# A change to a kernel

A Trainium2 kernel in raw Bass. Each change is traced through the code before it is run; then its result is given, and at the end why.

## The inputs

From the reference program:

~~~python
kernel_name = 'mk_gnn_resnorm_d2_gnn_r8_a703b8'
~~~

The reference program's inputs, by name, type and shape:

~~~text
x: float32 [6250, 160]
src: int32 [200000]
dst: int32 [200000]
edge_attr_16: float32 [200000, 16]
edge_attr_32: float32 [200000, 32]
edge_attr_4: float32 [200000, 4]
node_vec1: float32 [6250, 1]
L0_gnn_W1: float32 [64, 8, 64]
L0_gnn_W2: float32 [32, 8, 64]
L0_gnn_W3: float32 [64, 8, 32]
L0_gnn_W4: float32 [32, 8, 32]
L0_gnn_Wm: float32 [160, 160]
L0_gnn_bm: float32 [160]
L0_gnn_Wu: float32 [320, 160]
L0_gnn_bu: float32 [160]
L1_gnn_Wfc1: float32 [16, 64]
L1_gnn_Wfc2: float32 [64, 192]
L1_gnn_Wsc0: float32 [64, 64]
L1_gnn_Wsc1: float32 [32, 32]
L1_gnn_Wl1_0: float32 [64, 64]
L1_gnn_Wl1_1: float32 [32, 32]
L1_gnn_Wl2_s: float32 [96, 64]
L1_gnn_Wl2_v: float32 [96, 32]
L1_gnn_Wa: float32 [96, 1]
~~~

## The kernel

This version passes the check below. Parts that the changes do not touch are left out, as marked.

~~~python
import concourse.bass as bass
from concourse import mybir
from contextlib import ExitStack
import numpy as np
fp32 = mybir.dt.float32
bf16 = mybir.dt.bfloat16
i32 = mybir.dt.int32
ALU = mybir.AluOpType
ACT = mybir.ActivationFunctionType
AX = mybir.AxisListType
# ... lines 11 to 17 stand in the diff
NODE_TILES = 50
# ... lines 19 to 31 stand in the diff
    pass
def alloc_rank(ctx, nc, g, banks):
    R = Rank()
    def sb(n, s, d=fp32):
        return ctx.enter_context(nc.sbuf_tensor(f"{g.name}_{n}", s, d))
    def sem(n):
# ... lines 38 to 60 stand in the diff
    R.s_onehot_ready = sem("onehot_ready")
    R.s_onehot_counted = sem("onehot_counted")
    R.s_counted = sem("counted")
    R.s_sums_ready = sem("sums_ready")
    R.s_sums_done = sem("sums_done")
    R.s_hi_t_ps = sem("hi_t_ps")
    R.s_hi_t_ready = sem("hi_t_ready")
    R.s_eq_ps = sem("eq_ps")
    R.s_earlier_ready = sem("earlier_ready")
    R.s_hist_ps = sem("hist_ps")
    R.s_count_ready = sem("count_ready")
    R.s_rank_ps = sem("rank_ps")
    R.s_rank_read = sem("rank_read")
    R.s_dve = sem("dve")
    R.s_tables_ready = sem("tables_ready")
    R.s_tables_out = sem("tables_out")
    R.s_rows_in = sem("rows_in")
# ... lines 78 to 84 stand in the diff
        ins.then_inc(R.s_dve, 1)
# ... lines 86 to 101 stand in the diff
        for par in range(2):
            dve.wait_ge(R.s_onehot_counted, t * 2 + par - 1)
# ... lines 104 to 258 stand in the diff
    out = {
# ... lines 260 to 274 stand in the diff
class Scatter:
    def __init__(self, ctx, nc, s_begun, name, width, in_order=False):
        self.name, self.width = name, width
        self.stage = ctx.enter_context(nc.sbuf_tensor(f"{name}_stage", [P, 2, WIDE if in_order else CHUNK, width], fp32))
        self.place = ctx.enter_context(nc.sbuf_tensor(f"{name}_place", [P, 2, CHUNK], i32))
        self.s_in = [ctx.enter_context(nc.semaphore(f"{name}_in{r}")) for r in range(2)]
        self.s_stored = [ctx.enter_context(nc.semaphore(f"{name}_stored{r}")) for r in range(2)] if in_order else None
        self.s_out = [ctx.enter_context(nc.semaphore(f"{name}_out{r}")) for r in range(2)]
        self.s_begun = s_begun
        self.s_staged = ctx.enter_context(nc.semaphore(f"{name}_staged"))
def load_attributes(engine, S, parts, t, r, size=CHUNK):
    for dram, at in parts:
        engine.dma_start(S.stage[:, r, 0:size, at:at + dram.shape[2]], dram[:, bass.ds((t * 2 + r) * size, size), :]).then_inc(S.s_in[r], 16)
def load_all_attributes(sp, S, parts):
    for r in range(2):
        load_attributes(sp, S, parts, 0, r)
    with sp.Fori(1, CHUNKS // 2) as t:
        for r in range(2):
            sp.wait_ge(S.s_out[r], t * (16 * CHUNK))
            load_attributes(sp, S, parts, t, r)
def scatter_records(nc, pool, S, n_parts, src, dst, R, out):
    def chunk(t, r, first):
# ... lines 297 to 303 stand in the diff
        nc.gpsimd.tensor_copy(S.stage[:, r, 0:CHUNK, S.width - 1].bitcast(i32), dst[:, at]).then_inc(S.s_staged, 1)
        nc.gpsimd.tensor_copy(S.place[:, r, :], R.pos_f[:, at]).then_inc(S.s_staged, 1)
        pool.wait_ge(S.s_in[r], (t + 1) * (16 * n_parts))
        pool.wait_ge(S.s_staged, c * 3 + 3)
        pool.sem_inc(S.s_begun, 1)
        for j in range(CHUNK):
            nc.gpsimd.indirect_dma_start(out=out, out_offset=bass.IndirectOffsetOnAxis(ap=S.place[:, r, j:j + 1], axis=0),
# ... lines 311 to 316 left out
    for r in range(2):
        pool.wait_ge(S.s_out[r], 16 * CHUNK * (CHUNKS // 2))
def store_records(nc, act, S, parts, src, dst, out):
    rows = out.rearrange("(p j) w -> p j w", p=P)
    def chunk(t, r):
        c = t * 2 + r
        at = bass.ds(c * WIDE, WIDE)
        act.wait_ge(S.s_in[r], (t + 1) * (16 * len(parts)))
        act.sem_inc(S.s_begun, 1)
        nc.scalar.copy(S.stage[:, r, :, S.width - 2].bitcast(i32), src[:, at]).then_inc(S.s_staged, 1)
        nc.scalar.copy(S.stage[:, r, :, S.width - 1].bitcast(i32), dst[:, at]).then_inc(S.s_staged, 1)
# ... lines 328 to 332 left out
    last = WIDES // 2 - 1
# ... lines 334 to 348 left out
def gnn_kernel(nc, A, out, scratch):
    D0 = 160
    NS, NV = 64, 32
    VG = 4
    G0, G1 = A["groupings"]
# ... lines 354 to 359 left out
    WIN = P
    rec0, rec1, f_tab, base_tab = scratch["rec0"], scratch["rec1"], scratch["f"], scratch["base"]
    outer = ExitStack()
    with outer:
# ... lines 364 to 367 left out
        def sem_in(ctx, stage=""):
            return lambda n: ctx.enter_context(nc.semaphore(stage + n))
        sb = sb_in(outer)
        rounds_i = sb("rounds", [1, 2], i32)
        def rounds_of(engine, which):
            return engine.value_load(rounds_i[0:1, which:which + 1], min_val=(G0, G1)[which].buckets // ROUND, max_val=(ROUNDS0, ROUNDS1)[which])
        s_begun = sem_in(outer)("begun")
        ident = sb("ident", [P, P])
        ident16 = sb("ident16", [P, P], bf16)
        iota = sb("iota", [P, P])
        with ExitStack() as ctx:
# ... lines 379 to 395 stand in the diff
                    for tile, dram in consts:
                        sp.dma_start(tile[:], dram).then_inc(s_const, 16)
                @block.vector
# ... lines 399 to 405 stand in the diff
            S1 = Scatter(ctx, nc, s_begun, "edges1", REC1, in_order=True)
            parts0 = [(A["edge_attr_32"], 0)]
            parts1 = [(A["edge_attr_16"], 0), (A["edge_attr_4"], 16)]
            def edges_out_of_order(engine):
                engine.wait_ge(s_order, 1)
# ... lines 411 to 418 stand in the diff
            n_falls = sb("n_falls", [P, 1])
            one = sb("one", [P, 1])
            s_falls, s_falls_ps = sem("s_falls"), sem("s_falls_ps")
            with nc.Block() as block:
                @block.sync
                def _(sp):
                    sp.dma_start(dst[:, :], A["dst"]).then_inc(s_dst, 16)
                    sp.dma_start(next_dst[:, :], A["next_dst"]).then_inc(s_next, 16)
                    sp.dma_start(src[:, :], A["src"]).then_inc(s_src, 16)
# ... lines 428 to 431 left out
                def _(dve):
                    nc.vector.memset(one[:, :], 1.0).then_inc(s_falls, 1)
                    dve.wait_ge(s_dst, 16)
                    dve.wait_ge(s_next, 16)
                    nc.vector.tensor_tensor(falls[:, :], dst[:, :], next_dst[:, :], ALU.is_gt).then_inc(s_falls, 1)
                    dve.wait_ge(s_falls, 2)
                    nc.vector.tensor_reduce(n_falls[:, :], falls[:, :], AX.X, ALU.add).then_inc(s_falls, 1)
# ... lines 439 to 455 stand in the diff
                        store_records(nc, act, S1, parts1, src, dst, rec1)
                @block.gpsimd
                def _(pool):
                    pool.wait_ge(s_src, 16)
                    pool.wait_ge(s_dst, 16)
                    scatter_records(nc, pool, S0, 1, src, dst, R0, rec0)
                    with pool.If(edges_out_of_order(pool) > 0):
                        scatter_records(nc, pool, S1, 2, src, dst, R1, rec1)
        sb = sb_in(outer)
# ... lines 465 to 469 left out
        with ExitStack() as ctx:
            sb, ps, sem = sb_in(ctx, "z_"), ps_in(ctx, "z_"), sem_in(ctx, "z_")
# ... lines 472 to 479 left out
            vis_start = sb("vis_start", [1, P * G0.cols], i32)
# ... lines 481 to 483 left out
            picked = sb("picked", [P, BATCHES0, BATCH0])
# ... lines 485 to 489 left out
            onehot = sb("onehot", [P, 2, BATCH0, 8])
# ... lines 491 to 495 left out
            ones = sb("ones", [P, 1])
# ... lines 497 to 501 left out
            s_zero, s_w, s_prep, s_dve = (sem(n) for n in ("zero", "w", "prep", "dve"))
# ... lines 503 to 513 left out
            tab = scratch["tables0"]
            FREE = {"z": RING, "za": 2, "zb": 2, "o_ps": 2, "o": 1, "win": 1, "acc": 2}
            def load_records(engine, visits, t, i):
                n = t * RING + i
# ... lines 518 to 524 stand in the diff
                def _(sp):
                    rounds = rounds_of(sp, 0)
                    sp.dma_start(vis_start[:, :], tab["start"].rearrange("(o v) -> o v", o=1)).then_inc(s_tab, 16)
                    sp.dma_start(first_node[:, :], tab["bucket"][0:G0.visits].rearrange("(o v) -> o v", o=1).broadcast_to([P, G0.visits])).then_inc(s_tab, 16)
                    sp.dma_start(spread[:, :], A["spread0"]).then_inc(s_tab, 16)
                    sp.dma_start(in_bucket[:, :], A["in_bucket0"]).then_inc(s_tab, 16)
# ... lines 531 to 546 left out
                    sp.dma_start(factor[:, :], A["factor0"]).then_inc(s_w, 16)
# ... lines 548 to 554 left out
                def _(pool):
                    rounds = rounds_of(pool, 0)
                    for tile in (w_es, w_ex, w_ey, w_ez, w_nz):
                        nc.gpsimd.memset(tile[:], 0.0).then_inc(s_zero, 1)
                    def group(t, i):
# ... lines 560 to 563 left out
                        for v in range(VG):
                            nc.gpsimd.indirect_dma_start(out=xg[:, i, v, :], out_offset=None, in_=A["x"],
                                                         in_offset=bass.IndirectOffsetOnAxis(ap=rec[:, i, v, REC0 - 1:REC0].bitcast(i32), axis=0)).then_inc(s_xg[i // 2], 16)
# ... lines 567 to 571 left out
                def _(dve):
                    rounds = rounds_of(dve, 0)
                    done = [0]
                    def link(ins):
                        done[0] += 1
                        ins.then_inc(s_dve, 1)
                        dve.wait_ge(s_dve, done[0])
# ... lines 579 to 590 left out
                    def products(t, h, g):
# ... lines 592 to 596 left out
                        nc.vector.tensor_tensor(rel[:, g % 2, :], rec[:, i, :, REC0 - 2].bitcast(i32), first_node[:, bass.ds(n * VG, VG)], ALU.subtract).then_inc(s_dve, 1)
# ... lines 598 to 605 left out
                    def add_window(k):
                        node = dve.value_load(win_i[0:1, bass.ds(k, 1)], min_val=0, max_val=NODE_ROWS - WIN)
# ... lines 608 to 644 left out
                def _(act):
                    rounds = rounds_of(act, 0)
# ... lines 647 to 680 left out
                def _(pe):
                    rounds = rounds_of(pe, 0)
                    def sums(t, h, g):
# ... lines 684 to 740 left out
        with ExitStack() as ctx:
            sb, ps, sem = sb_in(ctx, "n_"), ps_in(ctx, "n_"), sem_in(ctx, "n_")
# ... lines 743 to 769 left out
            ps_t = [ps(f"ps_t{r}", [P, 512]) for r in range(2)]
            ps_f = [ps(f"ps_f{r}", [P, 512]) for r in range(2)]
            ps_s = [ps(f"ps_s{r}", [P, 512]) for r in range(2)]
# ... lines 773 to 979 left out
        with ExitStack() as ctx:
            sb, ps, sem = sb_in(ctx, "e_"), ps_in(ctx, "e_"), sem_in(ctx, "e_")
            AHEAD = 4
            RING = AHEAD * GPB1
            PAIRS = BATCH1 // 2
            wfc1 = sb("wfc1", [P, PAIRS, P])
            wfc2 = sb("wfc2", [P, 2, 192])
            vis_start = sb("vis_start", [1, P * G1.cols], i32)
            first_node = sb("first_node", [P, G1.visits])
            same = sb("same", [P, G1.visits])
# ... lines 990 to 992 left out
            onehot = sb("onehot", [P, AHEAD, BATCH1, 4, 32], bf16)
# ... lines 994 to 999 left out
            ones = sb("ones", [P, 1], bf16)
            ps_t = ps("ps_t", [P, 512])
            ps_h = ps("ps_h", [P, PAIRS, P])
            ps_w = ps("ps_w", [P, GPB1, 2, 2, 256])
            ps_m = ps("ps_m", [P, 2, 512])
            s_zero, s_w, s_prep, s_dve = (sem(n) for n in ("zero", "w", "prep", "dve"))
# ... lines 1006 to 1019 left out
            def load_records(engine, visits, t, h, first):
# ... lines 1021 to 1026 left out
                for v in visits:
                    row = engine.value_load(vis_start[0:1, bass.ds(k * BATCH1 + v, 1)], min_val=0, max_val=N_EDGES)
                    engine.dma_start(rec[:, h, v, :], rec1[bass.ds(row, P), :]).then_inc(s_rec[h], 16)
            with nc.Block() as block:
                @block.sync
                def _(sp):
                    rounds = rounds_of(sp, 1)
# ... lines 1034 to 1048 left out
                def _(pool):
                    rounds = rounds_of(pool, 1)
# ... lines 1051 to 1068 left out
                def _(dve):
                    rounds = rounds_of(dve, 1)
# ... lines 1071 to 1079 left out
                    def onehots(t, h, first=False):
                        k = t * AHEAD + h
                        if not first:
                            dve.wait_ge(s_m, (k - AHEAD + 1) * PAIRS)
                        dve.wait_ge(s_rec[h], (t + 1) * LOADED)
                        rows = rec[:, h, :, :]
                        nc.vector.tensor_tensor(rel[:, h % 2, :], rows[:, :, REC1 - 1].bitcast(i32), first_node[:, bass.ds(k * BATCH1, BATCH1)], ALU.subtract).then_inc(s_dve, 1)
                        dve.wait_ge(s_dve, k * 2 + 1)
                        oh = onehot[:, h, :, 3, :]
                        nc.vector.tensor_tensor(oh, iota[:, 0:32].unsqueeze(1).broadcast_to([P, BATCH1, 32]),
                                                rel[:, h % 2, :].unsqueeze(2).broadcast_to([P, BATCH1, 32]), ALU.is_equal).then_inc(s_dve, 1)
                        dve.wait_ge(s_dve, k * 2 + 2)
                        nc.vector.tensor_tensor(onehot_sh[:, h, :, :, :], oh.unsqueeze(2).broadcast_to([P, BATCH1, 4, 32]),
                                                rows[:, :, 16:20].unsqueeze(3).broadcast_to([P, BATCH1, 4, 32]), ALU.mult).then_inc(s_oh, 1)
# ... lines 1094 to 1151 left out
                def _(act):
                    rounds = rounds_of(act, 1)
# ... lines 1154 to 1204 left out
                def _(pe):
                    rounds = rounds_of(pe, 1)
# ... lines 1207 to 1273 left out
        with ExitStack() as ctx:
            sb, ps, sem = sb_in(ctx, "f_"), ps_in(ctx, "f_"), sem_in(ctx, "f_")
# ... lines 1276 to 1283 left out
            AHEAD = 4
# ... lines 1285 to 1287 left out
            base = sb("base", [P, 2, D0])
            count = sb("count", [P, 2, 4])
# ... lines 1290 to 1301 left out
            s_last = sem("last")
# ... lines 1303 to 1308 left out
            def load_sums(engine, half):
                def load(t, h, first):
# ... lines 1311 to 1314 left out
                    for b in (2 * half, 2 * half + 1):
                        row = engine.value_load(last_i[0:1, bass.ds(i * 4 + b, 1)], min_val=0, max_val=G1.visits - 1)
# ... lines 1317 to 1324 left out
            with nc.Block() as block:
# ... lines 1326 to 1394 left out
                def _(act):
# ... lines 1396 to 1404 left out
                    def load_base(i, r, first=False):
                        if not first:
                            act.wait_ge(s_y, i - 1)
                        act.dma_start(base[:, r, :], base_tab[bass.ds(i * P, P), :]).then_inc(s_base[r], 16)
                    def store(i, r):
                        act.wait_ge(s_x2, i + 1)
                        act.dma_start(out[bass.ds(i * P, P), :], x2[:, r, :]).then_inc(s_out[r], 16)
# ... lines 1412 to 1465 left out
def _vectors_by_component(n):
    import numpy as np
    return np.concatenate([np.arange(64), 64 + 3 * np.arange(n)[None, :].repeat(3, 0).reshape(3, n).ravel() + np.repeat(np.arange(3), n)])
def kernel(**inputs):
    import numpy as np
# ... lines 1471 to 1477 stand in the diff
        return np.concatenate([v, np.full((rows - v.shape[0],) + v.shape[1:], value, v.dtype)])
    x = np.ascontiguousarray(pad(a["x"][:, cols], NODE_ROWS))
    z_cols, x_cols, y_cols = (8 + 3 * np.arange(8) + c for c in (2, 0, 1))
    edge_cols = np.concatenate([z_cols, np.arange(8), x_cols, y_cols])
    Wu = a["L0_gnn_Wu"]
    arrays = {
        "src": pad(a["src"], SLOTS, PAD_NODE).reshape(P, TILES),
        "dst": pad(a["dst"], SLOTS, PAD_NODE).reshape(P, TILES),
# ... lines 1486 to 1515 left out
    arrays["factor2"] = f2.astype(np.float32)
    nc = bacc.Bacc("TRN2", target_bir_lowering=False, num_devices=1)
    f32, int32 = my.dt.float32, my.dt.int32
    A, given = {"groupings": (G0, G1)}, {}
    for n, v in arrays.items():
        v = np.ascontiguousarray(v)
        given["in_" + n] = v
        A[n] = nc.dram_tensor("in_" + n, v.shape, my.dt.from_np(v.dtype), kind="ExternalInput").ap()
# ... lines 1524 to 1530 stand in the diff
    out = nc.dram_tensor("out", (NODE_ROWS, 160), f32, kind="ExternalOutput").ap()
    gnn_kernel(nc, A, out, S)
    r = run_bass_kernel_spmd(nc, [given], core_ids=[0])
    got = r.results[0]["out"]
    back = np.empty(160, np.int64)
    back[cols] = np.arange(160)
    return np.ascontiguousarray(got[:N_NODES][:, back])
~~~

## The check

Each version is built for the chip and then run in the instruction-level simulator with its race detector on. The run must end, and the outputs must be finite and agree with the reference within bounds. A version can fail by a data race, a semaphore race, a deadlock, NaN or inf, wrong values, a read of memory that it has not written, or a refusal by the build. The simulator fills memory that was never written with NaN and refuses most reads of bytes that still belong to an earlier tile. The race detector takes semaphore waits and drains, with what follows from them, as order. Queue order serves between TensorE's matmuls and transposes, except in the row-tile case below; on another engine it does not order a compute instruction's write after an earlier compute instruction's read, whatever the distance. It also counts as data races, when nothing orders them, two engines on one PSUM bank and 32-partition quadrant, reads included; two matmuls from different row tiles of one tiling mode into one bank and quadrant; and two Pool instructions in which different Q7 cores both read or both write the same 16 partitions, the cores being counted from each operand's start partition. A wait on an engine's compute instruction covers its earlier compute instructions. Most reads of SBUF or PSUM bytes last written under another tensor's name are refused, padding included.

## Change 1, to the kernel above

~~~diff
--- before.py
+++ after.py
@@ -11,7 +11,8 @@
 P = 128
 N_NODES = 6250
 N_EDGES = 200000
-GROUPS = 16
+GROUPS = 8
+Q = GROUPS // 4
 TILES = 1568
 STEPS = TILES // GROUPS
 SLOTS = P * TILES
@@ -19,13 +20,18 @@
 NODE_ROWS = NODE_TILES * P
 PAD_NODE = NODE_ROWS - 1
 ROUND = 32
-DIGIT = 32
+HI, LO = 32, 64
+LO_BITS = 6
+SPAN = 8
 class Grouping:
-    def __init__(self, name, shift):
-        self.name, self.shift = name, shift
+    def __init__(self, name, shift, by_tile):
+        self.name, self.shift, self.by_tile = name, shift, by_tile
         self.width = 1 << shift
         self.buckets = -(-N_NODES // self.width)
-        most = self.buckets + N_EDGES // P
+        self.step = SPAN // self.width
+        self.tiles = -(-N_EDGES // P)
+        self.tile_cols = -(-(self.tiles + ROUND) // P)
+        most = self.tiles + self.buckets // self.step if by_tile else self.buckets + N_EDGES // P
         self.visits = -(-most // ROUND) * ROUND
         self.cols = -(-self.visits // P)
 class Rank:
@@ -38,23 +44,29 @@
         return ctx.enter_context(nc.semaphore(f"{g.name}_{n}"))
     R.digit_i = sb("digit_i", [P, TILES], i32)
     R.digits = sb("digits", [P, 2, TILES], bf16)
-    R.onehot = sb("onehot", [P, 2, 2, GROUPS, DIGIT], bf16)
-    R.hi_t = sb("hi_t", [P, 4, P], bf16)
-    R.hi_t32 = sb("hi_t32", [P, 4, P])
+    R.onehot_hi = sb("onehot_hi", [P, 2, GROUPS, HI], bf16)
+    R.onehot_lo = sb("onehot_lo", [P, 2, GROUPS, LO], bf16)
+    R.hi_t = sb("hi_t", [P, Q, P], bf16)
+    R.hi_t32 = sb("hi_t32", [P, Q, P])
     R.earlier = sb("earlier", [P, GROUPS, P], bf16)
-    R.count = sb("count", [P, 4, 4, DIGIT])
-    R.fresh = sb("fresh", [P, 4, 4, DIGIT])
-    R.by_group = sb("by_group", [P, 4, DIGIT])
-    R.picked = sb("picked", [P, GROUPS, DIGIT])
+    R.count = sb("count", [P, Q, 4, LO])
+    R.fresh = sb("fresh", [P, Q, 4, LO])
+    R.by_group = sb("by_group", [P, Q, LO])
+    R.picked = sb("picked", [P, GROUPS, LO])
     R.pos_f = sb("pos_f", [P, TILES])
-    R.small = sb("small", [P, 16, DIGIT])
-    R.small_i = sb("small_i", [P, 2, DIGIT], i32)
-    R.vb_row = sb("vb_row", [P, g.buckets + 1])
+    R.small = sb("small", [P, 16, LO])
+    R.small_i = sb("small_i", [P, 2, LO], i32)
+    row = P * g.tile_cols if g.by_tile else g.buckets
+    R.vb_row = sb("vb_row", [P, row + 1])
     R.s_row = sb("s_row", [P, g.buckets])
-    R.ds_row = sb("ds_row", [P, g.buckets])
-    R.mask = sb("mask", [P, g.buckets])
-    R.junk = sb("junk", [P, g.buckets])
-    R.ones = sb("ones", [P, max(g.buckets, DIGIT)])
+    R.ds_row = sb("ds_row", [P, row])
+    R.mask = sb("mask", [P, row])
+    R.junk = sb("junk", [P, row])
+    R.ones = sb("ones", [P, row])
+    if g.by_tile:
+        R.tile_last = sb("tile_last", [P, g.tile_cols])
+        R.last_row = sb("last_row", [P, row + 1])
+        R.steps_i = sb("steps_i", [P, row], i32)
     R.vtab = sb("vtab", [P, 4, g.cols])
     R.vtab_i = sb("vtab_i", [P, g.cols], i32)
     R.ps_t, R.ps_eq, R.ps_g, R.ps_h, R.ps_s = banks
@@ -78,7 +90,7 @@
     R.s_visits_ready = sem("visits_ready")
     R.s_visits_out = sem("visits_out")
     return R
-def rank_vector(nc, dve, g, R, C, node, s_node, rounds):
+def rank_vector(nc, dve, g, R, C, node, s_node, rounds, needed=None):
     done = [0]
     def link(ins):
         done[0] += 1
@@ -86,16 +98,18 @@
         dve.wait_ge(R.s_dve, done[0])
     link(nc.vector.memset(R.ones[:, :], 1.0))
     dve.wait_ge(s_node, 16)
-    link(nc.vector.tensor_scalar(R.digit_i[:, :], node[:, :], g.shift + 5, None, ALU.logical_shift_right))
+    link(nc.vector.tensor_scalar(R.digit_i[:, :], node[:, :], g.shift + LO_BITS, None, ALU.logical_shift_right))
     link(nc.vector.tensor_copy(R.digits[:, 0, :], R.digit_i[:, :]))
-    link(nc.vector.tensor_scalar(R.digit_i[:, :], node[:, :], g.shift, DIGIT - 1, ALU.logical_shift_right, ALU.bitwise_and))
+    link(nc.vector.tensor_scalar(R.digit_i[:, :], node[:, :], g.shift, LO - 1, ALU.logical_shift_right, ALU.bitwise_and))
     link(nc.vector.tensor_copy(R.digits[:, 1, :], R.digit_i[:, :]))
     def onehots(step, par):
-        return nc.vector.tensor_tensor(
-            R.onehot[:, par, :, :, :],
-            R.digits[:, :, bass.ds(step * GROUPS, GROUPS)].unsqueeze(3).broadcast_to([P, 2, GROUPS, DIGIT]),
-            C["iota"][:, 0:DIGIT].unsqueeze(1).unsqueeze(1).broadcast_to([P, 2, GROUPS, DIGIT]),
-            ALU.is_equal)
+        for d, (tile, size) in enumerate(((R.onehot_hi, HI), (R.onehot_lo, LO))):
+            last = nc.vector.tensor_tensor(
+                tile[:, par, :, :], R.digits[:, d, bass.ds(step * GROUPS, GROUPS)].unsqueeze(2).broadcast_to([P, GROUPS, size]),
+                C["iota"][:, 0:size].unsqueeze(1).broadcast_to([P, GROUPS, size]), ALU.is_equal)
+            if d == 0:
+                last.then_inc(R.s_onehot_ready, 1)
+        return last
     for par in range(2):
         onehots(par, par).then_inc(R.s_onehot_ready, 1)
     with dve.Fori(1, STEPS // 2) as t:
@@ -104,155 +118,228 @@
             onehots(t * 2 + par, par).then_inc(R.s_onehot_ready, 1)
     small = R.small
     dve.wait_ge(R.s_counted, 1)
-    own = C["own_group"].unsqueeze(1).broadcast_to([P, 4, 4, DIGIT])
+    own = C["own_group"].unsqueeze(1).broadcast_to([P, Q, 4, LO])
     link(nc.vector.tensor_tensor(R.fresh[:, :, :, :], R.ps_h[:, :, :, :], own, ALU.mult))
     link(nc.vector.tensor_reduce(R.by_group[:, :, :], R.fresh[:, :, :, :].rearrange("p q g l -> p q l g"), AX.X, ALU.add))
     nc.vector.tensor_reduce(small[:, 0, :], R.by_group[:, :, :].rearrange("p q l -> p l q"), AX.X, ALU.add).then_inc(R.s_sums_ready, 1)
     dve.wait_ge(R.s_sums_done, 1)
-    link(nc.vector.tensor_copy(small[:, 1:3, :], R.ps_s[:, 0:2 * DIGIT].rearrange("p (a l) -> p a l", l=DIGIT)))
-    link(nc.vector.tensor_tensor_scan(small[:, 3, :], R.ones[:, 0:DIGIT], small[:, 1, :], 0.0, ALU.mult, ALU.add))
+    link(nc.vector.tensor_copy(small[:, 1:3, :], R.ps_s[:, 0:2 * LO].rearrange("p (a l) -> p a l", l=LO)))
+    link(nc.vector.tensor_tensor_scan(small[:, 3, :], R.ones[:, 0:LO], small[:, 1, :], 0.0, ALU.mult, ALU.add))
     link(nc.vector.tensor_scalar(small[:, 4, :], small[:, 1, :], float(P - 1), None, ALU.add))
     link(nc.vector.tensor_copy(R.small_i[:, 0, :], small[:, 4, :]))
     link(nc.vector.tensor_scalar(R.small_i[:, 1, :], R.small_i[:, 0, :], 7, None, ALU.logical_shift_right))
     link(nc.vector.tensor_copy(small[:, 5, :], R.small_i[:, 1, :]))
     link(nc.vector.tensor_scalar(small[:, 6, :], small[:, 5, :], 1.0, None, ALU.max))
-    link(nc.vector.tensor_tensor_scan(small[:, 7, :], R.ones[:, 0:DIGIT], small[:, 6, :], 0.0, ALU.mult, ALU.add))
-    link(nc.vector.tensor_copy(small[:, 8, 0:1], small[:, 3, DIGIT - 1:DIGIT]))
-    nc.vector.tensor_copy(small[:, 8, 1:2], small[:, 7, DIGIT - 1:DIGIT]).then_inc(R.s_sums_ready, 1)
+    link(nc.vector.tensor_tensor_scan(small[:, 7, :], R.ones[:, 0:LO], small[:, 6, :], 0.0, ALU.mult, ALU.add))
+    link(nc.vector.tensor_copy(small[:, 8, 0:1], small[:, 3, LO - 1:LO]))
+    nc.vector.tensor_copy(small[:, 8, 1:2], small[:, 7, LO - 1:LO]).then_inc(R.s_sums_ready, 1)
     dve.wait_ge(R.s_sums_done, 2)
-    link(nc.vector.tensor_copy(small[:, 8, 2:4], R.ps_s[:, 2 * DIGIT:2 * DIGIT + 2]))
+    link(nc.vector.tensor_copy(small[:, 8, 2:4], R.ps_s[:, 2 * LO:2 * LO + 2]))
     link(nc.vector.tensor_tensor(small[:, 9, :], small[:, 3, :], small[:, 1, :], ALU.subtract))
     link(nc.vector.tensor_scalar(small[:, 9, :], small[:, 9, :], small[:, 8, 2:3], None, ALU.add))
     link(nc.vector.tensor_tensor(small[:, 10, :], small[:, 7, :], small[:, 6, :], ALU.subtract))
     link(nc.vector.tensor_scalar(small[:, 10, :], small[:, 10, :], small[:, 8, 3:4], None, ALU.add))
     nc.vector.scalar_tensor_tensor(small[:, 11, :], small[:, 10, :], -float(P), small[:, 9, :], ALU.mult, ALU.add).then_inc(R.s_tables_ready, 1)
     link(nc.vector.tensor_tensor(small[:, 13, :], small[:, 9, :], small[:, 2, :], ALU.add))
-    for q in range(4):
-        last = nc.vector.tensor_tensor(R.count[:, q, :, :], C["own_group"], small[:, 13, :].unsqueeze(1).broadcast_to([P, 4, DIGIT]), ALU.mult)
-        if q < 3:
+    for q in range(Q):
+        last = nc.vector.tensor_tensor(R.count[:, q, :, :], C["own_group"], small[:, 13, :].unsqueeze(1).broadcast_to([P, 4, LO]), ALU.mult)
+        if q < Q - 1:
             link(last)
             link(nc.vector.tensor_tensor(small[:, 13, :], small[:, 13, :], R.by_group[:, q, :], ALU.add))
     last.then_inc(R.s_count_ready, 1)
-    for par in range(2):
-        onehots(par, par).then_inc(R.s_onehot_ready, 1)
-    first = done[0]
-    per_step = 2
-    def place(step, par):
-        base = step * per_step + first
-        dve.wait_ge(R.s_hist_ps, step + 1)
-        nc.vector.tensor_tensor(R.fresh[:, :, :, :], R.ps_h[:, :, :, :], own, ALU.mult).then_inc(R.s_dve, 1)
-        dve.wait_ge(R.s_rank_ps, step + 1)
-        nc.vector.tensor_tensor(R.picked[:, :, :], R.ps_g[:, :, :], R.onehot[:, par, 1, :, :], ALU.mult).then_inc(R.s_dve, 1)
-        dve.wait_ge(R.s_dve, base + 1)
-        nc.vector.tensor_tensor(R.count[:, :, :, :], R.count[:, :, :, :], R.fresh[:, :, :, :], ALU.add).then_inc(R.s_count_ready, 1)
-        dve.wait_ge(R.s_dve, base + 2)
-        nc.vector.tensor_reduce(R.pos_f[:, bass.ds(step * GROUPS, GROUPS)], R.picked[:, :, :], AX.X, ALU.add).then_inc(R.s_rank_read, 1)
-    with dve.Fori(0, STEPS // 2 - 1) as t:
+    def places():
+        first = done[0]
+        per_step = 2
         for par in range(2):
-            place(t * 2 + par, par)
-            onehots(t * 2 + par + 2, par).then_inc(R.s_onehot_ready, 1)
-    for par in range(2):
-        place(STEPS - 2 + par, par)
-    done[0] = first + per_step * STEPS
-    dve.wait_ge(R.s_rows_in, 32)
-    link(nc.vector.tensor_scalar(R.small[0:1, 14, 0:1], R.vb_row[0:1, g.buckets:], float(ROUND - 1), None, ALU.add))
-    link(nc.vector.tensor_copy(R.small_i[0:1, 0, 0:1], R.small[0:1, 14, 0:1]))
-    link(nc.vector.tensor_scalar(rounds, R.small_i[0:1, 0, 0:1], 5, None, ALU.logical_shift_right))
-    nc.vector.tensor_copy(R.ds_row[:, 0:1], R.s_row[:, 0:1]).then_inc(R.s_dve, 1)
-    done[0] += 1
-    link(nc.vector.tensor_tensor(R.ds_row[:, 1:], R.s_row[:, 1:], R.s_row[:, :g.buckets - 1], ALU.subtract))
-    for c in range(g.cols):
-        link(nc.vector.tensor_scalar(R.mask[:, :], R.vb_row[:, 0:g.buckets], C["visit_" + g.name][:, c:c + 1], None, ALU.is_le))
-        link(nc.vector.tensor_tensor_reduce(out=R.junk[:, :], in0=R.mask[:, :], in1=R.ones[:, 0:g.buckets], scale=1.0, scalar=0.0,
-                                            op0=ALU.mult, op1=ALU.add, accum_out=R.vtab[:, 0, c:c + 1]))
-        link(nc.vector.tensor_tensor_reduce(out=R.junk[:, :], in0=R.mask[:, :], in1=R.ds_row[:, :], scale=1.0, scalar=0.0,
-                                            op0=ALU.mult, op1=ALU.add, accum_out=R.vtab[:, 1, c:c + 1]))
-    link(nc.vector.tensor_scalar(R.vtab[:, 2, :], R.vtab[:, 0, :], -1.0, None, ALU.add))
-    link(nc.vector.scalar_tensor_tensor(R.vtab[:, 3, :], C["visit_" + g.name][:, 0:g.cols], float(P), R.vtab[:, 1, :], ALU.mult, ALU.add))
-    link(nc.vector.tensor_scalar(R.vtab[:, 3, :], R.vtab[:, 3, :], float(N_EDGES), None, ALU.min))
-    nc.vector.tensor_copy(R.vtab_i[:, :], R.vtab[:, 3, :]).then_inc(R.s_visits_ready, 1)
-def rank_tensor(nc, pe, g, R, C):
+            onehots(par, par).then_inc(R.s_onehot_ready, 1)
+        def place(step, par):
+            base = step * per_step + first
+            dve.wait_ge(R.s_hist_ps, step + 1)
+            nc.vector.tensor_tensor(R.fresh[:, :, :, :], R.ps_h[:, :, :, :], own, ALU.mult).then_inc(R.s_dve, 1)
+            dve.wait_ge(R.s_rank_ps, step + 1)
+            nc.vector.tensor_tensor(R.picked[:, :, :], R.ps_g[:, :, :], R.onehot_lo[:, par, :, :], ALU.mult).then_inc(R.s_dve, 1)
+            dve.wait_ge(R.s_dve, base + 1)
+            nc.vector.tensor_tensor(R.count[:, :, :, :], R.count[:, :, :, :], R.fresh[:, :, :, :], ALU.add).then_inc(R.s_count_ready, 1)
+            dve.wait_ge(R.s_dve, base + 2)
+            nc.vector.tensor_reduce(R.pos_f[:, bass.ds(step * GROUPS, GROUPS)], R.picked[:, :, :], AX.X, ALU.add).then_inc(R.s_rank_read, 1)
+        with dve.Fori(0, STEPS // 2 - 1) as t:
+            for par in range(2):
+                place(t * 2 + par, par)
+                onehots(t * 2 + par + 2, par).then_inc(R.s_onehot_ready, 1)
+        for par in range(2):
+            place(STEPS - 2 + par, par)
+        done[0] = first + per_step * STEPS
+    def count_rounds(n_visits):
+        link(nc.vector.tensor_scalar(R.small[0:1, 14, 0:1], n_visits, float(ROUND - 1), None, ALU.add))
+        link(nc.vector.tensor_copy(R.small_i[0:1, 0, 0:1], R.small[0:1, 14, 0:1]))
+        link(nc.vector.tensor_scalar(rounds, R.small_i[0:1, 0, 0:1], 5, None, ALU.logical_shift_right))
+    def sum_below(row, values, bound, out):
+        n = row.shape[-1]
+        link(nc.vector.tensor_scalar(R.mask[:, 0:n], row, bound, None, ALU.is_le))
+        link(nc.vector.tensor_tensor_reduce(out=R.junk[:, 0:n], in0=R.mask[:, 0:n], in1=values, scale=1.0, scalar=0.0,
+                                            op0=ALU.mult, op1=ALU.add, accum_out=out))
+    def visits_by_tile():
+        tiles = P * g.tile_cols
+        vb, ds = R.vb_row[:, 0:tiles], R.ds_row[:, :]
+        dve.wait_ge(R.s_rows_in, 16)
+        for c in range(g.tile_cols):
+            sum_below(R.s_row[:, :], R.ones[:, 0:g.buckets], C["tile_end"][:, c:c + 1], R.tile_last[:, c:c + 1])
+        nc.vector.tensor_scalar(R.tile_last[:, :], R.tile_last[:, :], -1.0, None, ALU.add).then_inc(R.s_tables_ready, 1)
+        link(nc.vector.memset(R.last_row[:, 0:1], 0.0))
+        dve.wait_ge(R.s_rows_in, 32)
+        link(nc.vector.tensor_tensor(ds, R.last_row[:, 1:], R.last_row[:, 0:tiles], ALU.subtract))
+        link(nc.vector.tensor_copy(R.steps_i[:, :], ds))
+        link(nc.vector.tensor_scalar(R.steps_i[:, :], R.steps_i[:, :], g.step.bit_length() - 1, None, ALU.logical_shift_right))
+        link(nc.vector.tensor_copy(ds, R.steps_i[:, :]))
+        link(nc.vector.tensor_scalar(ds, ds, 1.0, None, ALU.add))
+        link(nc.vector.memset(R.vb_row[:, 0:1], 0.0))
+        link(nc.vector.tensor_tensor_scan(R.vb_row[:, 1:], R.ones[:, :], ds, 0.0, ALU.mult, ALU.add))
+        count_rounds(R.vb_row[0:1, g.tiles:g.tiles + 1])
+        link(nc.vector.scalar_tensor_tensor(R.last_row[:, 0:tiles], vb, -float(g.step), R.last_row[:, 0:tiles], ALU.mult, ALU.add))
+        nc.vector.tensor_copy(ds[:, 0:1], R.last_row[:, 0:1]).then_inc(R.s_dve, 1)
+        done[0] += 1
+        link(nc.vector.tensor_tensor(ds[:, 1:], R.last_row[:, 1:tiles], R.last_row[:, 0:tiles - 1], ALU.subtract))
+        for c in range(g.cols):
+            visit = C["visit_" + g.name][:, c:c + 1]
+            sum_below(vb, R.ones[:, :], visit, R.vtab[:, 0, c:c + 1])
+            link(nc.vector.tensor_tensor_reduce(out=R.junk[:, :], in0=R.mask[:, :], in1=ds, scale=1.0, scalar=0.0,
+                                                op0=ALU.mult, op1=ALU.add, accum_out=R.vtab[:, 1, c:c + 1]))
+        link(nc.vector.scalar_tensor_tensor(R.vtab[:, 2, :], C["visit_" + g.name][:, 0:g.cols], float(g.step), R.vtab[:, 1, :], ALU.mult, ALU.add))
+        link(nc.vector.tensor_scalar(R.vtab[:, 2, :], R.vtab[:, 2, :], float(g.buckets - 1), None, ALU.min))
+        link(nc.vector.tensor_scalar(R.vtab[:, 3, :], R.vtab[:, 0, :], float(P), -float(P), ALU.mult, ALU.add))
+        link(nc.vector.tensor_scalar(R.vtab[:, 3, :], R.vtab[:, 3, :], float(g.tiles * P), None, ALU.min))
+        nc.vector.tensor_copy(R.vtab_i[:, :], R.vtab[:, 3, :]).then_inc(R.s_visits_ready, 1)
+    def visits_by_bucket():
+        dve.wait_ge(R.s_rows_in, 32)
+        count_rounds(R.vb_row[0:1, g.buckets:])
+        nc.vector.tensor_copy(R.ds_row[:, 0:1], R.s_row[:, 0:1]).then_inc(R.s_dve, 1)
+        done[0] += 1
+        link(nc.vector.tensor_tensor(R.ds_row[:, 1:], R.s_row[:, 1:], R.s_row[:, :g.buckets - 1], ALU.subtract))
+        for c in range(g.cols):
+            link(nc.vector.tensor_scalar(R.mask[:, :], R.vb_row[:, 0:g.buckets], C["visit_" + g.name][:, c:c + 1], None, ALU.is_le))
+            link(nc.vector.tensor_tensor_reduce(out=R.junk[:, :], in0=R.mask[:, :], in1=R.ones[:, 0:g.buckets], scale=1.0, scalar=0.0,
+                                                op0=ALU.mult, op1=ALU.add, accum_out=R.vtab[:, 0, c:c + 1]))
+            link(nc.vector.tensor_tensor_reduce(out=R.junk[:, :], in0=R.mask[:, :], in1=R.ds_row[:, :], scale=1.0, scalar=0.0,
+                                                op0=ALU.mult, op1=ALU.add, accum_out=R.vtab[:, 1, c:c + 1]))
+        link(nc.vector.tensor_scalar(R.vtab[:, 2, :], R.vtab[:, 0, :], -1.0, None, ALU.add))
+        link(nc.vector.scalar_tensor_tensor(R.vtab[:, 3, :], C["visit_" + g.name][:, 0:g.cols], float(P), R.vtab[:, 1, :], ALU.mult, ALU.add))
+        link(nc.vector.tensor_scalar(R.vtab[:, 3, :], R.vtab[:, 3, :], float(N_EDGES), None, ALU.min))
+        nc.vector.tensor_copy(R.vtab_i[:, :], R.vtab[:, 3, :]).then_inc(R.s_visits_ready, 1)
+    if needed is None:
+        places()
+        visits_by_tile() if g.by_tile else visits_by_bucket()
+    else:
+        visits_by_tile() if g.by_tile else visits_by_bucket()
+        with dve.If(needed(dve) > 0):
+            places()
+def rank_tensor(nc, pe, g, R, C, needed=None):
     def counts(par, start, stop):
-        for q in range(4):
-            hi, lo = (R.onehot[:, par, d, 4 * q:4 * q + 4, :].rearrange("p g k -> p (g k)") for d in range(2))
-            last = nc.tensor.matmul(R.ps_h[:, q, :, :], hi, lo, start=start and q == 0, stop=stop and q == 3)
+        for q in range(Q):
+            hi, lo = (tile[:, par, 4 * q:4 * q + 4, :].rearrange("p g k -> p (g k)") for tile in (R.onehot_hi, R.onehot_lo))
+            last = nc.tensor.matmul(R.ps_h[:, q, :, :], hi, lo, start=start and q == 0, stop=stop and q == Q - 1)
         return last
     for par in range(2):
-        pe.wait_ge(R.s_onehot_ready, par + 1)
+        pe.wait_ge(R.s_onehot_ready, par * 2 + 2)
         counts(par, par == 0, False).then_inc(R.s_onehot_counted, 1)
     with pe.Fori(1, STEPS // 2 - 1) as t:
         for par in range(2):
-            pe.wait_ge(R.s_onehot_ready, t * 2 + par + 1)
+            pe.wait_ge(R.s_onehot_ready, t * 4 + (par * 2 + 2))
             counts(par, False, False).then_inc(R.s_onehot_counted, 1)
     for par in range(2):
-        pe.wait_ge(R.s_onehot_ready, STEPS - 1 + par)
+        pe.wait_ge(R.s_onehot_ready, (STEPS - 1 + par) * 2)
         last = counts(par, False, par == 1)
         last.then_inc(R.s_onehot_counted if par == 0 else R.s_counted, 1)
     pe.wait_ge(R.s_sums_ready, 1)
-    nc.tensor.matmul(R.ps_s[:, 0:DIGIT], C["all_groups"], R.small[:, 0, :], start=True, stop=True)
-    nc.tensor.matmul(R.ps_s[:, DIGIT:2 * DIGIT], C["groups_before"], R.small[:, 0, :], start=True, stop=True).then_inc(R.s_sums_done, 1)
+    nc.tensor.matmul(R.ps_s[:, 0:LO], C["all_groups"], R.small[:, 0, :], start=True, stop=True)
+    nc.tensor.matmul(R.ps_s[:, LO:2 * LO], C["groups_before"], R.small[:, 0, :], start=True, stop=True).then_inc(R.s_sums_done, 1)
     pe.wait_ge(R.s_sums_ready, 2)
-    nc.tensor.matmul(R.ps_s[:, 2 * DIGIT:2 * DIGIT + 2], C["digits_before"], R.small[:, 8, 0:2], start=True, stop=True).then_inc(R.s_sums_done, 1)
+    nc.tensor.matmul(R.ps_s[:, 2 * LO:2 * LO + 2], C["digits_before"], R.small[:, 8, 0:2], start=True, stop=True).then_inc(R.s_sums_done, 1)
     def step(s, par, first):
-        pe.wait_ge(R.s_onehot_ready, s + STEPS + 1)
-        for q in range(4):
-            last = nc.tensor.transpose(R.ps_t[:, q, :], R.onehot[:, par, 0, 4 * q:4 * q + 4, :].rearrange("p g d -> p (g d)"), C["ident16"])
+        pe.wait_ge(R.s_onehot_ready, s * 2 + (STEPS * 2 + 2))
+        for q in range(Q):
+            last = nc.tensor.transpose(R.ps_t[:, q, :], R.onehot_hi[:, par, 4 * q:4 * q + 4, :].rearrange("p g d -> p (g d)"), C["ident16"])
         last.then_inc(R.s_hi_t_ps, 1)
         pe.wait_ge(R.s_count_ready, s + 1)
         counts(par, True, True).then_inc(R.s_hist_ps, 1)
         if not first:
-            pe.wait_ge(R.s_earlier_ready, s * 4)
-        for b in range(4):
+            pe.wait_ge(R.s_earlier_ready, s * Q)
+        for b in range(Q):
             nc.tensor.matmul(R.ps_eq[:, 4 * b:4 * b + 4, :], C["ident16"], C["not_earlier"], start=True, stop=False)
         pe.wait_ge(R.s_hi_t_ready, s * 2 + 2)
-        for b in range(4):
-            for q in range(4):
-                hi_t = R.hi_t[32 * b:32 * b + 32, q, :]
-                last = nc.tensor.matmul(R.ps_eq[:, 4 * b + q, :], hi_t, hi_t, start=False, stop=(q == 3), tile_position=(32 * b, 0))
-            last.then_inc(R.s_eq_ps, 1)
+        for slot in range(GROUPS):
+            b, q = slot // Q, slot % Q
+            hi_t = R.hi_t[32 * b:32 * b + 32, q, :]
+            last = nc.tensor.matmul(R.ps_eq[:, slot, :], hi_t, hi_t, start=False, stop=(slot % 4 == 3), tile_position=(32 * b, 0))
+            if slot % 4 == 3:
+                last.then_inc(R.s_eq_ps, 1)
         if not first:
             pe.wait_ge(R.s_rank_read, s)
-        for q in range(4):
+        for q in range(Q):
             nc.tensor.matmul(R.ps_g[:, 4 * q:4 * q + 4, :], R.hi_t32[:, q, :], R.count[:, q, :, :], start=(q == 0), stop=False)
         for slot in range(GROUPS):
-            b, q = slot // 4, slot % 4
-            if q == 0:
-                pe.wait_ge(R.s_earlier_ready, s * 4 + b + 1)
-            last = nc.tensor.matmul(R.ps_g[:, 4 * q + b, :], R.earlier[:, slot, :], R.onehot[:, par, 1, 4 * q + b, :],
+            b, q = slot // Q, slot % Q
+            if slot % 4 == 0:
+                pe.wait_ge(R.s_earlier_ready, s * Q + slot // 4 + 1)
+            last = nc.tensor.matmul(R.ps_g[:, 4 * q + b, :], R.earlier[:, slot, :], R.onehot_lo[:, par, 4 * q + b, :],
                                     start=False, stop=(slot == GROUPS - 1))
         last.then_inc(R.s_rank_ps, 1)
-    for par in range(2):
-        step(par, par, par == 0)
-    with pe.Fori(1, STEPS // 2) as t:
+    def places():
         for par in range(2):
-            step(t * 2 + par, par, False)
-def rank_scalar(nc, act, g, R, C, D):
+            step(par, par, par == 0)
+        with pe.Fori(1, STEPS // 2) as t:
+            for par in range(2):
+                step(t * 2 + par, par, False)
+    if needed is None:
+        places()
+    else:
+        with pe.If(needed(pe) > 0):
+            places()
+def rank_scalar(nc, act, g, R, C, D, needed=None):
     def step(s, first):
         act.wait_ge(R.s_hi_t_ps, s + 1)
         if not first:
             act.wait_ge(R.s_rank_ps, s)
         nc.scalar.copy(R.hi_t[:, :, :], R.ps_t[:, :, :]).then_inc(R.s_hi_t_ready, 1)
         nc.scalar.copy(R.hi_t32[:, :, :], R.ps_t[:, :, :]).then_inc(R.s_hi_t_ready, 1)
-        for b in range(4):
-            act.wait_ge(R.s_eq_ps, s * 4 + b + 1)
+        for b in range(Q):
+            act.wait_ge(R.s_eq_ps, s * Q + b + 1)
             nc.scalar.activation(R.earlier[:, 4 * b:4 * b + 4, :], R.ps_eq[:, 4 * b:4 * b + 4, :], ACT.Relu).then_inc(R.s_earlier_ready, 1)
-    for s in range(2):
-        step(s, s == 0)
-    with act.Fori(1, STEPS // 2) as t:
-        for par in range(2):
-            step(t * 2 + par, False)
+    def places():
+        for s in range(2):
+            step(s, s == 0)
+        with act.Fori(1, STEPS // 2) as t:
+            for par in range(2):
+                step(t * 2 + par, False)
     def row(a, n):
         return a[0:n].rearrange("(o b) -> o b", o=1).broadcast_to([P, n])
-    act.wait_ge(R.s_tables_ready, 1)
-    act.dma_start(D["vb"].rearrange("(h l) -> h l", l=DIGIT), R.small[0:DIGIT, 10, :]).then_inc(R.s_tables_out, 16)
-    act.dma_start(D["s"].rearrange("(h l) -> h l", l=DIGIT), R.small[0:DIGIT, 11, :]).then_inc(R.s_tables_out, 16)
-    act.wait_ge(R.s_tables_out, 32)
-    act.dma_start(R.vb_row[:, :], row(D["vb"], g.buckets + 1)).then_inc(R.s_rows_in, 16)
-    act.dma_start(R.s_row[:, :], row(D["s"], g.buckets)).then_inc(R.s_rows_in, 16)
-    act.wait_ge(R.s_visits_ready, 1)
-    act.dma_start(D["bucket"].rearrange("(p c) -> p c", c=g.cols), R.vtab[:, 2, :]).then_inc(R.s_visits_out, 16)
-    act.dma_start(D["start"].rearrange("(p c) -> p c", c=g.cols), R.vtab_i[:, :]).then_inc(R.s_visits_out, 16)
-    act.wait_ge(R.s_visits_out, 32)
+    def tables():
+        act.wait_ge(R.s_tables_ready, 1)
+        if g.by_tile:
+            tiles = P * g.tile_cols
+            act.dma_start(D["s"].rearrange("(h l) -> h l", l=LO), R.small[0:HI, 9, :]).then_inc(R.s_tables_out, 16)
+            act.wait_ge(R.s_tables_out, 16)
+            act.dma_start(R.s_row[:, :], row(D["s"], g.buckets)).then_inc(R.s_rows_in, 16)
+            act.wait_ge(R.s_tables_ready, 2)
+            act.dma_start(D["vb"][0:tiles].rearrange("(p c) -> p c", c=g.tile_cols), R.tile_last[:, :]).then_inc(R.s_tables_out, 16)
+            act.wait_ge(R.s_tables_out, 32)
+            act.dma_start(R.last_row[:, 1:], row(D["vb"], tiles)).then_inc(R.s_rows_in, 16)
+        else:
+            act.dma_start(D["vb"].rearrange("(h l) -> h l", l=LO), R.small[0:HI, 10, :]).then_inc(R.s_tables_out, 16)
+            act.dma_start(D["s"].rearrange("(h l) -> h l", l=LO), R.small[0:HI, 11, :]).then_inc(R.s_tables_out, 16)
+            act.wait_ge(R.s_tables_out, 32)
+            act.dma_start(R.vb_row[:, :], row(D["vb"], g.buckets + 1)).then_inc(R.s_rows_in, 16)
+            act.dma_start(R.s_row[:, :], row(D["s"], g.buckets)).then_inc(R.s_rows_in, 16)
+        act.wait_ge(R.s_visits_ready, 1)
+        act.dma_start(D["bucket"].rearrange("(p c) -> p c", c=g.cols), R.vtab[:, 2, :]).then_inc(R.s_visits_out, 16)
+        act.dma_start(D["start"].rearrange("(p c) -> p c", c=g.cols), R.vtab_i[:, :]).then_inc(R.s_visits_out, 16)
+        act.wait_ge(R.s_visits_out, 32)
+    if needed is None:
+        places()
+        tables()
+    else:
+        tables()
+        with act.If(needed(act) > 0):
+            places()
 def rank_constants(groupings):
     k = np.arange(P)
     gp, hi = k // 32, k % 32
@@ -260,15 +347,17 @@
         "iota": np.tile(np.arange(P, dtype=np.float32), (P, 1)),
         "ident": np.eye(P, dtype=np.float32),
         "not_earlier": np.tile(-(k[:, None] >= k[None, :]).astype(np.float32), (1, 4)),
-        "own_group": np.repeat(gp[:, None] == np.arange(4)[None, :], DIGIT, axis=1).astype(np.float32),
+        "own_group": np.repeat(gp[:, None] == np.arange(4)[None, :], LO, axis=1).astype(np.float32),
         "all_groups": (hi[:, None] == hi[None, :]).astype(np.float32),
         "groups_before": ((hi[:, None] == hi[None, :]) & (gp[:, None] < gp[None, :])).astype(np.float32),
         "digits_before": ((gp[:, None] == gp[None, :]) & (hi[:, None] < hi[None, :])).astype(np.float32),
     }
     for g in groupings:
         out["visit_" + g.name] = np.arange(P * g.cols, dtype=np.float32).reshape(P, g.cols)
+        if g.by_tile:
+            out["tile_end"] = (np.arange(P * g.tile_cols, dtype=np.float32) * P + (P - 1)).reshape(P, g.tile_cols)
     return out
-CHUNK = GROUPS
+CHUNK = 2 * GROUPS
 CHUNKS = TILES // CHUNK
 WIDE = 28
 WIDES = TILES // WIDE
@@ -297,7 +386,7 @@
         c = t * 2 + r
         if not first:
             pool.wait_ge(S.s_out[r], t * (16 * CHUNK))
-        pool.wait_ge(R.s_rank_read, c + 1)
+        pool.wait_ge(R.s_rank_read, c * 2 + 2)
         pool.sem_inc(S.s_begun, 1)
         at = bass.ds(c * CHUNK, CHUNK)
         nc.gpsimd.tensor_copy(S.stage[:, r, 0:CHUNK, S.width - 2].bitcast(i32), src[:, at]).then_inc(S.s_staged, 1)
@@ -379,17 +468,18 @@
             sb, sem = sb_in(ctx), sem_in(ctx)
             src = sb("src", [P, TILES], i32)
             dst = sb("dst", [P, TILES], i32)
-            iota16 = sb("iota16", [P, DIGIT], bf16)
+            iota16 = sb("iota16", [P, LO], bf16)
             not_earlier32 = sb("not_earlier32", [P, 4 * P])
             not_earlier = sb("not_earlier", [P, 4 * P], bf16)
-            own_group = sb("own_group", [P, 4, DIGIT])
+            own_group = sb("own_group", [P, 4, LO])
             sums = {n: sb(n, [P, P]) for n in ("all_groups", "groups_before", "digits_before")}
             visit_no = {g.name: sb("visit_" + g.name, [P, g.cols]) for g in (G0, G1)}
+            tile_end = sb("tile_end", [P, G0.tile_cols])
             s_const, s_made = sem("s_const"), sem("s_made")
             C = {"iota": iota16, "ident16": ident16[:, :], "not_earlier": not_earlier[:, :], "own_group": own_group[:, :, :],
-                 **{n: t[:, :] for n, t in sums.items()}, **{"visit_" + n: t for n, t in visit_no.items()}}
-            consts = [(ident, A["ident"]), (iota, A["iota"]), (not_earlier32, A["not_earlier"]), (own_group, A["own_group"].rearrange("p (g l) -> p g l", l=DIGIT))]
-            consts += [(sums[n], A[n]) for n in sums] + [(visit_no[n], A["visit_" + n]) for n in visit_no]
+                 **{n: t[:, :] for n, t in sums.items()}, **{"visit_" + n: t for n, t in visit_no.items()}, "tile_end": tile_end}
+            consts = [(ident, A["ident"]), (iota, A["iota"]), (not_earlier32, A["not_earlier"]), (own_group, A["own_group"].rearrange("p (g l) -> p g l", l=LO))]
+            consts += [(sums[n], A[n]) for n in sums] + [(visit_no[n], A["visit_" + n]) for n in visit_no] + [(tile_end, A["tile_end"])]
             with nc.Block() as block:
                 @block.sync
                 def _(sp):
@@ -399,7 +489,7 @@
                 def _(dve):
                     dve.wait_ge(s_const, 16 * len(consts))
                     nc.vector.tensor_copy(ident16[:, :], ident[:, :])
-                    nc.vector.tensor_copy(iota16[:, :], iota[:, 0:DIGIT])
+                    nc.vector.tensor_copy(iota16[:, :], iota[:, 0:LO])
                     nc.vector.tensor_copy(not_earlier[:, :], not_earlier32[:, :]).then_inc(s_made, 1)
             out_of_order = sb("out_of_order", [1, 1], i32)
             s_src, s_dst, s_next, s_order = (sem(n) for n in ("s_src", "s_dst", "s_next", "s_order"))
@@ -411,8 +501,8 @@
                 return engine.value_load(out_of_order[0:1, 0:1], min_val=0, max_val=SLOTS)
             S0 = Scatter(ctx, nc, s_begun, "edges0", REC0)
             ps = ps_in(ctx)
-            banks = (ps("rank_t", [P, 4, P], bf16), ps("rank_eq", [P, GROUPS, P]), ps("rank_g", [P, GROUPS, DIGIT]),
-                     ps("rank_h", [P, 4, 4, DIGIT]), ps("rank_s", [P, 3 * DIGIT]))
+            banks = (ps("rank_t", [P, Q, P], bf16), ps("rank_eq", [P, GROUPS, P]), ps("rank_g", [P, GROUPS, LO]),
+                     ps("rank_h", [P, Q, 4, LO]), ps("rank_s", [P, 3 * LO]))
             R0, R1 = alloc_rank(ctx, nc, G0, banks), alloc_rank(ctx, nc, G1, banks)
             next_dst = sb("next_dst", [P, TILES], i32)
             falls = sb("falls", [P, TILES])
@@ -439,17 +529,17 @@
                     dve.wait_ge(s_falls_ps, 1)
                     nc.vector.tensor_copy(out_of_order[:, :], R0.ps_s[0:1, 0:1]).then_inc(s_order, 1)
                     rank_vector(nc, dve, G0, R0, C, src, s_src, rounds_i[0:1, 0:1])
-                    rank_vector(nc, dve, G1, R1, C, dst, s_dst, rounds_i[0:1, 1:2])
+                    rank_vector(nc, dve, G1, R1, C, dst, s_dst, rounds_i[0:1, 1:2], edges_out_of_order)
                 @block.tensor
                 def _(pe):
                     pe.wait_ge(s_falls, 3)
                     nc.tensor.matmul(R0.ps_s[0:1, 0:1], n_falls[:, :], one[:, :], start=True, stop=True).then_inc(s_falls_ps, 1)
                     rank_tensor(nc, pe, G0, R0, C)
-                    rank_tensor(nc, pe, G1, R1, C)
+                    rank_tensor(nc, pe, G1, R1, C, edges_out_of_order)
                 @block.scalar
                 def _(act):
                     rank_scalar(nc, act, G0, R0, C, scratch["tables0"])
-                    rank_scalar(nc, act, G1, R1, C, scratch["tables1"])
+                    rank_scalar(nc, act, G1, R1, C, scratch["tables1"], edges_out_of_order)
                     with act.If(edges_out_of_order(act) < 1):
                         act.wait_ge(s_src, 16)
                         act.wait_ge(s_dst, 16)
@@ -518,7 +608,7 @@
                 engine.wait_ge(s_z, n + 1)
                 engine.sem_inc(s_begun, 1)
                 for v in visits:
-                    row = engine.value_load(vis_start[0:1, bass.ds(n * VG + v, 1)], min_val=0, max_val=N_EDGES)
+                    row = engine.value_load(vis_start[0:1, bass.ds(n * VG + v, 1)], min_val=0, max_val=G0.tiles * P)
                     engine.dma_start(rec[:, i, v, :], rec0[bass.ds(row, P), :]).then_inc(s_rec[i // 2], 16)
             with nc.Block() as block:
                 @block.sync
@@ -1471,7 +1561,7 @@
     import concourse.bacc as bacc
     from concourse import mybir as my
     from concourse.bass_utils import run_bass_kernel_spmd
-    G0, G1 = Grouping("src", 3), Grouping("dst", 5)
+    G0, G1 = Grouping("src", 2, True), Grouping("dst", 5, False)
     a = {k: np.asarray(v) for k, v in inputs.items()}
     cols = _vectors_by_component(32)
     def pad(v, rows, value=0):
@@ -1524,7 +1614,7 @@
     def scratch(n, shape, dt=f32):
         return nc.dram_tensor(n, shape, dt, kind="Internal").ap()
     def tables(g):
-        return {"vb": scratch(f"{g.name}_vb", (1024,)), "s": scratch(f"{g.name}_s", (1024,)),
+        return {"vb": scratch(f"{g.name}_vb", (HI * LO,)), "s": scratch(f"{g.name}_s", (HI * LO,)),
                 "bucket": scratch(f"{g.name}_bucket", (P * g.cols,)), "start": scratch(f"{g.name}_start", (P * g.cols,), int32)}
     S = {"rec0": scratch("rec0", (SLOTS, 34)), "rec1": scratch("rec1", (SLOTS, 22)), "f": scratch("f", (NODE_ROWS, 160)),
          "base": scratch("base", (NODE_ROWS, 160)), "sums": scratch("sums", (G1.visits, P, 161)), "tables0": tables(G0), "tables1": tables(G1)}
~~~

### Trace

1. The diff, in order.
- Constants: `GROUPS` 16 to 8, `Q` = 2, `STEPS` = 1568/8 = 196, digits split into `HI` = 32 and `LO` = 64.
- `Grouping`: adds `by_tile`, `step`, `tiles`, `tile_cols`.
- `alloc_rank`: `onehot` becomes `onehot_hi`/`onehot_lo`, row buffers take the length `row`, and `tile_last`, `last_row`, `steps_i` are new.
- `rank_vector`: two increments of `s_onehot_ready` per step; `places`, `visits_by_tile`, `visits_by_bucket`; order depends on `needed`.
- `rank_tensor`: waits doubled, loops over `Q`, the `ps_eq` loop rewritten by `slot`.
- `rank_scalar`: `Q` loops, `tables` split out, `If`.
- Constants and scatter: `CHUNK` stays 16, `s_rank_read` wait becomes `c * 2 + 2`, `tile_end` loaded.
- PSUM: `rank_t`, `rank_eq`, `rank_g`, `rank_h`, `rank_s` reshaped.
- `load_records` bound, groupings `("src", 2, True)` and `("dst", 5, False)`, scratch of 2048 entries.

2. Sizes. G0: `buckets` = ceil(6250/4) = 1563, `tiles` = ceil(200000/128) = 1563, `tile_cols` = ceil(1595/128) = 13, `row` = 1664. `most` = 1563 + 1563//2 = 2344, so `visits` = 2368 and `cols` = 19. The old figure was 782 + 1562 = 2344, so the later phases see the same count. Largest digit for src: 6399 >> 8 = 24, below `HI`; for dst 6399 >> 11 = 3. The scratch `s` of 2048 holds 1563 and `vb` holds 1664. These bounds close.

3. SBUF space. G0's seven rows of 1664 words take about 46.6 KB and `s_row` 6.3 KB, against about 18.8 KB before. `onehot` shrinks from 4096 to 3072 bytes, `earlier` from 4096 to 2048, `hi_t` and `hi_t32` halve, `small` grows by 2048. A rough sum of the visible tiles of this scope (src, dst, next_dst, falls, two ranks, two scatters, constants) is near 175 KB. The Trainium skill's SBUF page puts the usable size near 208 KiB, so there is slack, subject to tiles in omitted lines.

4. PSUM shapes. `rank_t` is 512 bytes, `rank_g` is 8·64·4 = 2048 bytes, `rank_h` is 2·4·64·4 = 2048 bytes, `rank_s` is 768 bytes, each within one bank. `rank_eq` [P, 8, 128] fp32 is 4096 bytes, so two banks: slots 0-3 in the first and slots 4-7 in the second. Before, 16 slots took four banks.

5. Do the `s_onehot_ready` counts agree? `onehots` increments once after the hi part and the caller once after the lo part, so step s of the first pass ends at 2s+2. PE waits `par * 2 + 2`, then `t * 4 + (par * 2 + 2)`: t=1, par=0 gives 6, which is step 2. The tail waits (195)·2 = 390 and 392, steps 194 and 195. The second pass waits `s * 2 + (STEPS * 2 + 2)`: s=0 gives 394 and s=195 gives 784. Total increments are 2·392 = 784. Counts close.

6. Reuse of the one-hots: the vector engine waits `s_onehot_counted >= t * 2 + par - 1`; for t=1, par=0 that is 1, the count of step 0. The reuse in `places` follows `s_hist_ps` and `s_rank_ps` in `place`, after which PE has finished reading that parity. This closes.

7. Histogram accumulation: `start=start and q == 0` clears the bank once, and q=1 writes other columns of it with clear bits, so it overwrites on the first step. Both are 128-row matmuls, so queue order serves. The final `stop` moves to `q == Q - 1`. `ps_g` uses the same scheme over 8·64 columns. These close.

8. The rewritten `ps_eq` loop. Lines: `b, q = slot // Q, slot % Q`, `hi_t = R.hi_t[32 * b:32 * b + 32, q, :]`, then a matmul into `R.ps_eq[:, slot, :]` with `tile_position=(32 * b, 0)`. By hand:
- slot 0: b=0, q=0, row tile 0, first bank.
- slot 1: b=0, q=1, row tile 0, first bank.
- slot 2: b=1, q=0, row tile 32, first bank.
- slot 3: b=1, q=1, row tile 32, first bank, increments `s_eq_ps`.
- slots 4 and 5: row tile 64, second bank.
- slots 6 and 7: row tile 96, second bank.
Question: do two row tiles write one bank and quadrant with nothing between? The output is all 128 partitions, so every quadrant is shared. Between slot 1 and slot 2 no wait and no drain is issued; the only semaphore act in the loop is the increment at slot 3. The old loop wrote `4 * b + q`, which with four 128-column slots per bank kept row tile b alone in bank b. The columns here are disjoint, but that does not help: the Trainium skill's PSUM page says different row tiles may not access the same bank at once and that such writes raise a collision or give wrong sums. The check counts exactly this pair as a data race and excepts row tiles from queue order.

9. Could something order that pair indirectly? `pe.wait_ge(R.s_hi_t_ready, s * 2 + 2)` precedes the whole loop and so orders neither slot against the other. The scalar engine's `Relu` waits for `s_eq_ps` only after slot 3. Across steps, `pe.wait_ge(R.s_earlier_ready, s * Q)` separates step s from s-1, yet the pair sits inside one step. The pair stays unordered on every trip, starting at step 0 of G0, where `needed` is None and `places` always runs.

10. Remaining places. `s_eq_ps` rises twice per step and `s * Q + b + 1` matches. `earlier[:, slot]` covers group 4q+b, and the `ps_g` matmul uses `4 * q + b` with the same b, q, so values agree. The pool's `c * 2 + 2` covers two steps of 8 for a chunk of 16; the last is 196, equal to `STEPS`.

11. `visits_by_tile`: `s_tables_ready` reaches 1 after `small[:, 9]` and 2 after `tile_last`; `tables` on the scalar engine waits 1 and then 2, and `s_rows_in` goes 16 then 32 with the second load issued only after the first was consumed. No cycle appears. `last_row[:, 0:1]` is set by memset and the rest by DMA, so nothing unwritten is read. For G1 the `If` conditions read the same flag on the engines, so skipped `places` stay matched with the pool's `If`.

12. Weighing: the build has room by the visible sum and the operands look legal. The first fault met is in step 0 of the G0 placement: slot 1 from row tile 0 and slot 2 from row tile 32 write the same bank of `ps_eq` unordered. It holds on every schedule, so the forecast is a data race of the PSUM bank kind.

Verdict before the run: it fails with a data race (chance of passing: 4 in 100).

### Result

The version failed with a data race.

~~~text
PsumBankConflict: PSUM bank conflict (core 0): PE WRITE(rank_eq) and the earlier PE WRITE(rank_eq) both use PSUM bank 1, partitions 0-31, and nothing orders them: the earlier instruction is PE instruction #404 and engine PE is only synchronized with PE instructions through #398. PSUM collision: two Tensor Engine matmuls from different row tiles (stationary operands at SBUF partitions 0 and 32, tiling mode 32x128) write the same PSUM bank quadrant (partitions 0-127 and 0-127) without ordering. The PE array runs different row tiles of one tiling mode concurrently; on trn2 this is NRT error 1004 (PSUM_COLLISION) at 4 or more fp32 columns per matmul and silently wrong sums at 1-2 columns.
Prior Instruction I-965 :  PE Matmult out=[dt.float32@rank_eq_set+128:[[1024, 128], [1, 128]]] in=[dt.bfloat16@src_hi_t_set+128:[[256, 32], [1, 128]], dt.bfloat16@src_hi_t_set+128:[[256, 32], [1, 128]]] start_tensor_calc=False stop_tensor_calc=False tile_size=(32, 128) tile_position=(0, 0) 
Current Instruction I-966 :  PE Matmult out=[dt.float32@rank_eq_set+256:[[1024, 128], [1, 128]]] in=[dt.bfloat16@src_hi_t_set+8192:[[256, 32], [1, 128]], dt.bfloat16@src_hi_t_set+8192:[[256, 32], [1, 128]]] start_tensor_calc=False stop_tensor_calc=False tile_size=(32, 128) tile_position=(32, 0) 
~~~

## Trying a fix

Step 8 found it: instructions I-965 and I-966 are slots 1 and 2, row tiles 0 and 32, at rank_eq+128 and +256 in bank 1. The repair must give each of four row tiles its own bank; rank_eq's former four banks provide that without another wait.

~~~diff
--- before.py
+++ after.py
@@ -264,11 +264,11 @@
         if not first:
             pe.wait_ge(R.s_earlier_ready, s * Q)
-        for b in range(Q):
-            nc.tensor.matmul(R.ps_eq[:, 4 * b:4 * b + 4, :], C["ident16"], C["not_earlier"], start=True, stop=False)
+        for b in range(4):
+            nc.tensor.matmul(R.ps_eq[:, b, 0:Q, :], C["ident16"], C["not_earlier"][:, 0:Q * P], start=True, stop=False)
         pe.wait_ge(R.s_hi_t_ready, s * 2 + 2)
         for slot in range(GROUPS):
             b, q = slot // Q, slot % Q
             hi_t = R.hi_t[32 * b:32 * b + 32, q, :]
-            last = nc.tensor.matmul(R.ps_eq[:, slot, :], hi_t, hi_t, start=False, stop=(slot % 4 == 3), tile_position=(32 * b, 0))
+            last = nc.tensor.matmul(R.ps_eq[:, b, q, :], hi_t, hi_t, start=False, stop=(q == Q - 1), tile_position=(32 * b, 0))
             if slot % 4 == 3:
                 last.then_inc(R.s_eq_ps, 1)
@@ -304,5 +304,5 @@
         for b in range(Q):
             act.wait_ge(R.s_eq_ps, s * Q + b + 1)
-            nc.scalar.activation(R.earlier[:, 4 * b:4 * b + 4, :], R.ps_eq[:, 4 * b:4 * b + 4, :], ACT.Relu).then_inc(R.s_earlier_ready, 1)
+            nc.scalar.activation(R.earlier[:, 4 * b:4 * b + 4, :].rearrange("p (b q) k -> p b q k", q=Q), R.ps_eq[:, 2 * b:2 * b + 2, 0:Q, :], ACT.Relu).then_inc(R.s_earlier_ready, 1)
     def places():
         for s in range(2):
@@ -502,5 +502,5 @@
             S0 = Scatter(ctx, nc, s_begun, "edges0", REC0)
             ps = ps_in(ctx)
-            banks = (ps("rank_t", [P, Q, P], bf16), ps("rank_eq", [P, GROUPS, P]), ps("rank_g", [P, GROUPS, LO]),
+            banks = (ps("rank_t", [P, Q, P], bf16), ps("rank_eq", [P, 4, 4, P]), ps("rank_g", [P, GROUPS, LO]),
                      ps("rank_h", [P, Q, 4, LO]), ps("rank_s", [P, 3 * LO]))
             R0, R1 = alloc_rank(ctx, nc, G0, banks), alloc_rank(ctx, nc, G1, banks)
~~~

Row tile 32b now writes only bank b of rank_eq, and each Relu reads the two finished banks into the same four slots of earlier, so the counts stay. The five rank tensors should again fill exactly eight banks, as in the first version. The new risk is the two-bank view; later code hidden by the first fault, such as the tile visits and left-out uses of the bucket width, weighs more. Chance of passing: 81 in 100.

The patched version passed the check.

The run confirms the four-bank layout, the narrowed seed and the two-bank `Relu` read together; no hunk was tested alone, and the patched version was not run on a chip. That `rank_eq` starts on a bank edge rests on `ps_in`, whose lines are left out. The patch cures the fault and adds no wait. A bank for each row tile was not the only repair, as the word "must" above suggests: where row tiles share a bank, a wait on the earlier tile's last matmul before the next tile's first one would also order them. It gives up the two-bank size of `rank_eq`: four banks are held again, half of each unused. The same code serves G1, so no further printed place needs mending.

## Why change 1 failed

In the kernel before the change, `4 * b + q` gave each `b` four slots, exactly one 2 KiB bank, so each row tile had its own. Slots 5 and 6 would meet the same way in the second bank. A chip would meet this fault too: the skill reports error 1004 at 4 or more fp32 columns per matmul, and here there are 128.

The trace in hindsight. Step 8 decided it before the run.

One detail of step 8 is false: "the only semaphore act in the loop is the increment at slot 3". The condition `slot % 4 == 3` also holds at slot 7, so there are two increments; neither lies between slots 1 and 2.

Step 3 rested partly on omitted lines, as it said; the build got as far as the simulator, which settles the space doubt for this version. The trace named no second fault, and the patched version, which keeps the counts of steps 5 and 10, passed.

To carry over. When a change moves or resizes the PSUM slots that row tiles write, recompute which 2 KiB bank and quadrants each `tile_position` row writes: row tiles that each had a bank may now share one.
